# A change to a kernel

A Trainium2 kernel in raw Bass. Each change is traced through the code before it is run; then its result is given, and at the end why.

## The inputs

From the reference program:

~~~python
kernel_name = 'mk_flamingo_gated_d1_seqx_r4_b1c8b3'
~~~

The reference program's inputs, by name, type and shape:

~~~text
x: float32 [16, 128, 512]
ctx_512: float32 [16, 128, 128]
g_xattn: float32 [1]
g_ffn: float32 [1]
L0_ffn_w_gate: float32 [2048, 512]
L0_ffn_w_up: float32 [2048, 512]
L0_ffn_w_down: float32 [512, 2048]
~~~

## The kernel

This version passes the check below. Parts that the changes do not touch are left out, as marked.

~~~python
from contextlib import ExitStack
import concourse.bass as bass
from concourse import mybir
F32 = mybir.dt.float32
BF16 = mybir.dt.bfloat16
ALU = mybir.AluOpType
ACT = mybir.ActivationFunctionType
AX_X = mybir.AxisListType.X
P = 128
NB = 16
E = 512
NKV, G, D = 8, 4, 16
NH = NKV * G
HALF = NH // 2
ROWS = 2 * D
SLOT = 32
QUARTERS = 4
LEAD = 7
CHUNK = 4
I = 2048
NC = I // P
NJ = E // P
UB = 4
NU = NB // UB
UT = UB * P
T8 = P // NC
NG = UT // T8
NCH = 12
GS = 3
CH = 2048
EPS = 1e-5
MAGIC = 12582912.0
C_E = float(E) ** -0.5
C_I = float(I) ** -0.5
QMAX = 127.0
class Index:
    def __init__(self, reg, const, stride=1):
        self.reg, self.const, self.stride = reg, const, stride
    def __add__(self, k):
        return Index(self.reg, self.const + k, self.stride)
    def times(self, m, add=0):
        if self.reg is None:
            return m * self.const + add
        return self.reg * (m * self.stride) + (m * self.const + add)
def reach(eng, sem, value):
    if not isinstance(value, int) or value > 0:
        eng.wait_ge(sem, value)
def reach_apart(eng, past, *pairs):
    values = [v if isinstance(v, int) else eng.to_reg(v) for _, v in pairs]
    eng.wait_ge(past, 1)
    for (sem, _), v in zip(pairs, values):
        reach(eng, sem, v)
def flamingo_block(nc, x, k_t, v, w, gates, ident, had, had16, g_mask, g_mask_t, t_mask, out):
    with ExitStack() as ctx:
        def sb(name, shape, dt):
            return ctx.enter_context(nc.sbuf_tensor(name, shape, dt))
        sems = {}
        def sem(name):
            if name not in sems:
                sems[name] = ctx.enter_context(nc.semaphore(name))
            return sems[name]
        ps = ctx.enter_context(nc.psum_tensor("ps", [P, 8, 512], F32))
        x_all = sb("x_all", [P, NB, E], F32)
        wst = sb("wst", [P, 25600], F32)
        reg = sb("reg", [P, 16384], F32)
# ... lines 66 to 69 left out
        def w_chunk(c):
            return wst[:, bass.ds(c * CH + 1024, CH)]
        def w_half(c, h):
            return wst[:, bass.ds(c * CH + (1024 + h * (CH // 2)), CH // 2)]
        def t_chunk(c):
            return tern[:, bass.ds(c * CH, CH)]
        at = [0]
        def carve(cols):
            at[0] += cols
            return reg[:, at[0] - cols:at[0]]
# ... lines 80 to 96 left out
        X = wst[:, 12288:20480].rearrange("p (g c t) -> p g c t", g=NG, c=NC)
        q1_t = wst[:, 20480:21504].bitcast(BF16).rearrange("p (j t) -> p j t", j=NJ)
        gs = [wst[:, 21504 + 512 * i:22016 + 512 * i] for i in range(GS)]
        q_int = wst[:, 23040:23552]
        xn, bf, xn_t = (wst[:, 23552 + 512 * i:24064 + 512 * i] for i in range(3))
        s_row = wst[:, 25088:25600]
        Y = reg[:, 0:8192].rearrange("p (g a) -> p g a", g=NG)
        Z = reg[:, 8192:16384].rearrange("p (g a) -> p g a", g=NG)
        q_z = reg[:, 0:4096].bitcast(BF16).rearrange("p (g a) -> p g a", g=NG)
        q2_t = reg[:, 8192:12288].bitcast(BF16).rearrange("p (c t) -> p c t", c=NC)
        q2_last = wst[:, 12288:16384].bitcast(BF16).rearrange("p (c t) -> p c t", c=NC)
        below = scratch4k[:, :].bitcast(BF16)
        ident_f = sb("ident_f", [P, P], F32)
        ident_b = sb("ident_b", [P, P], BF16)
        had_f = sb("had_f", [P, P], F32)
        had16_f = sb("had16_f", [P, P], F32)
        ones_f = sb("ones_f", [P, P], F32)
        gm = sb("gm", [P, NG + 3 * (P // T8)], F32)
        gmt = sb("gmt", [NG, UB, P], F32)
        t8m = sb("t8m", [P, T8], F32)
# ... lines 117 to 133 left out
        q_sc = diag[0:NG, :].rearrange("g (c t) -> g c t", c=NC)
        m8u = sb("m8u", [P, T8], F32)
        q_b = sb("q_b", [P, 512], BF16)
        su = sb("su", [NG, 2, T8], F32)
        mz = sb("mz", [P, NG], F32)
        cz = sb("cz", [NG, 6, T8], F32)
        z_sc = sb("z_sc", [P, NG], F32)
        f_sel = sb("f_sel", [P, UB, T8], F32)
        f_tok = sb("f_tok", [P, UB], F32)
        C_BANKS = 2
        M_BANK = ps[:, 7, 0:256].bitcast(BF16)
        FIRST_TURN, FIRST_HAD, SECOND_TURN = (2, 5, 8, 11), (4, 6, 9, 12), (6, 9, 12, 15)
        LAST_DVE, LAST_ACT, LAST_POOL = (0, 3, 5), (1, 7), (2, 4, 6)
        TURN_BANKS, LAST_BANKS = (4, 5), (4, 5, 0, 1)
        FRONTS = {13: (0,), 14: (1,), 15: (2, 3)}
        FIRST_BANKS = (1, 4)
        G_BANKS = (0, 2)
        U_BANKS = (1, 3, 6)
        T_BANK = ps[:, 7, :]
        O_BANK = ps[:, 6, :]
        block = ctx.enter_context(nc.Block())
        def attention(step, middle=None):
            for b in range(-4, 17):
                step(b, "sums" if 1 <= b <= 6 else "ternary" if 7 <= b <= 12 else None)
                if b == 6 and middle:
                    middle()
        def exists(n):
            return 0 <= n < NB
        @block.sync
        def _(sp):
            def load_keys(c):
                for kv in range(NKV):
                    i, a = kv % 4, kv // 4
                    sp.dma_start(kpad[c % 2][32 * i + D * a:32 * i + D * a + D, :, a, :],
                                 k_t.rearrange("(d k) (b t) -> k d b t", k=NKV, b=NB)[kv, :, CHUNK * c:CHUNK * c + CHUNK, :]
                                 ).then_inc(sem(f"k_in{c % 2}"), 16)
            def load_values(c):
                sp.dma_start(v_raw.rearrange("p (b n) -> p b n", b=CHUNK),
                             v[CHUNK * c:CHUNK * c + CHUNK].rearrange("b t n -> t b n")).then_inc(sem("v_in"), 16)
            def load_x(c):
                sp.dma_start(x_all[:, 4 * c:4 * c + 4, :],
                             x[4 * c:4 * c + 4].rearrange("b t e -> t b e")).then_inc(sem(f"x_in{c}"), 16)
            sp.dma_start(x_all[:, 0, :], x[0]).then_inc(sem("x_zero"), 16)
            sp.dma_start(ident_f[:, :], ident).then_inc(sem("ident_in"), 16)
            sp.wait_ge(sem("k_zero"), 1)
            load_keys(0)
            sp.dma_start(x_all[:, 1:4, :], x[1:4].rearrange("b t e -> t b e")).then_inc(sem("x_in0"), 16)
            load_values(0)
            for dst, src in ((graw, gates), (had_f, had), (had16_f, had16), (t8m, t_mask)):
                sp.dma_start(dst[:, :], src).then_inc(sem("const_in"), 16)
            sp.dma_start(gm[:, :], g_mask).then_inc(sem("const_in"), 16)
            sp.dma_start(gmt[:, :, :], g_mask_t).then_inc(sem("const_in"), 16)
            sp.wait_ge(sem("k_zero"), 2)
            load_keys(1)
            load_x(1)
            sp.wait_ge(sem("v_set"), 1)
            load_values(1)
            load_x(2)
            load_x(3)
            for c in (2, 3):
                sp.wait_ge(sem("cols_done"), QUARTERS * CHUNK * (c - 1))
                load_keys(c)
                sp.wait_ge(sem("v_set"), c)
                load_values(c)
            def store(u):
                for tb in range(UB):
                    reach_apart(sp, sem("x_zero"), (sem("out_done"), u.times(UB, tb + 1)))
                    sp.dma_start(out[u.times(UB, tb)], x_all[:, u.times(UB, tb), :]).then_inc(sem("stored"), 16)
            with sp.Fori(0, NU) as i:
                store(Index(i, 0))
            sp.wait_ge(sem("stored"), 16 * NB)
# ... lines 205 to 218 left out
            def rsqrt(n, ready, done, par):
                reach(pool, sem(ready), n.times(1, 1))
                pool.tensor_tensor(rstd[:, par:par + 1], ve[:, par:par + 1], mhalf[:, :],
                                   ALU.pow).then_inc(sem(done), 1)
            def rsqrt_q(n):
                if not exists(n):
                    return
                pool.wait_ge(sem("ve_done"), n + 1)
                pool.tensor_tensor(rstd[:, n % 2:n % 2 + 1], ve[:, n % 2:n % 2 + 1], mhalf[:, :],
                                   ALU.pow).then_inc(sem("rs_done"), 1)
            def place_values(c):
                pool.wait_ge(sem("v_in"), 16 * (c + 1))
                reach(pool, sem("pv_done"), 2 * CHUNK * (c - 1))
                pool.tensor_copy(v_pad[c % 2][:, :, :, 0:D].rearrange("p b k d -> p (b k) d"),
                                 v_raw.rearrange("p (m d) -> p m d", d=D)).then_inc(sem("v_set"), 1)
# ... lines 234 to 251 left out
            def add_attention(n, kvh):
                if not exists(n):
                    return
                pool.wait_ge(sem("fin_done"), 2 * n + kvh + 1)
                xv = x_all[:, n, :].rearrange("p (d h) -> p d h", d=D)[:, :, HALF * kvh:HALF * kvh + HALF]
                pool.tensor_tensor(xv, xv, att[kvh], ALU.add).then_inc(sem(f"x1_done{kvh}"), 1)
            def step(b, weights):
                split_max(b + 1)
                add_attention(b - 1, 0)
                add_attention(b - 1, 1)
                rsqrt_q(b + 4)
                if b in (-1, 0, 4, 8):
                    place_values((b + 4) // 4)
                for tb in FRONTS.get(b, ()):
                    rsqrt(Index(None, tb), "f_ve", "f_rs", 2)
            attention(step)
            def rsqrt4(u):
                for tb in range(UB):
                    rsqrt(Index(u.reg, UB * u.const + tb, UB) if u.reg is not None else Index(None, UB * u.const + tb),
                          "f_ve", "f_rs", 2)
            def scale(u, pieces=range(8)):
                reach(pool, sem("c_sc"), u.times(1, 1))
                for p in pieces:
                    z = Z[:, 8 * p:8 * p + 8, :]
                    sc = z_sc[:, 8 * p:8 * p + 8].unsqueeze(2).broadcast_to([P, 8, P])
                    pool.tensor_tensor(z, z, sc, ALU.mult).then_inc(sem("z_scaled"), 1)
# ... lines 278 to 282 left out
        def _(pe):
# ... lines 284 to 287 left out
            def strip(i):
                return slice(32 * i, 32 * i + ROWS)
# ... lines 290 to 329 left out
            def turn_out(n, kvh):
# ... lines 331 to 344 left out
                for g in range(G):
                    last = pe.transpose(T_BANK[:, P * g:P * g + P], o_t[kvh][:, P * g:P * g + P], ident_f[:, :])
                last.then_inc(sem("to_done"), 1)
            def turn_max(n):
                if not exists(n):
# ... lines 350 to 355 left out
                for g in range(G):
                    last = pe.transpose(M_BANK[:, P * g:P * g + P], m_parts[:, P * g:P * g + P], ident_b[:, :])
                last.then_inc(sem("tm_done"), 1)
            def turn_queries(n):
                if not exists(n):
# ... lines 361 to 366 left out
                for j in range(NJ):
                    last = pe.transpose(T_BANK[:, P * j:P * j + P], q_norm[n % 2][:, P * j:P * j + P], ident_f[:, :])
                last.then_inc(sem("tq_done"), 1)
            def step(b, weights):
                quarter(b, 0)
# ... lines 372 to 385 left out
            def middle():
                pe.wait_ge(sem("abs_done"), 2 * NCH)
                pe.wait_ge(sem("qt_done"), 10)
                pe.matmul(T_BANK[:, 0:2 * NCH], ones_f[:, :], part[:, :], start=True, stop=True).then_inc(sem("wsum_pe"), 1)
            def first_turn(n, xn=xn):
                reach(pe, sem("f_b2"), n.times(2, 2))
                reach(pe, sem("f_xt"), n.times(1))
                for j in range(NJ):
                    last = pe.transpose(ps[:, 0, P * j:P * j + P], xn[:, P * j:P * j + P], ident_f[:, :])
                last.then_inc(sem("f_t1"), 1)
            def first_had(n, bank=1):
                reach(pe, sem("f_xt"), n.times(1, 1))
                reach(pe, sem("f_qf"), n.times(1, 0 if bank == 1 and n.reg is not None else -1))
                for j in range(NJ):
                    last = pe.matmul(ps[:, bank, P * j:P * j + P], xn_t[:, P * j:P * j + P], had_f[:, :],
                                     start=True, stop=True)
                last.then_inc(sem("f_h"), 1)
            def second_turn(n, tb):
                reach(pe, sem("f_qb"), n.times(1, 1))
                reach(pe, sem("f_q1"), n.times(1))
                for j in range(NJ):
                    pe.transpose(ps[:, 2, 64 * j:64 * j + 64].bitcast(BF16), q_b[:, P * j:P * j + P], ident_b[:, :])
# ... lines 408 to 416 left out
            def batch(u, tb):
                return Index(u.reg, UB * u.const + tb, UB)
            def quantise_input(u, step):
                for tb in range(UB):
                    if step == FIRST_TURN[tb]:
                        first_turn(batch(u, tb))
                    if step == FIRST_HAD[tb]:
                        first_had(batch(u, tb))
                    if step == SECOND_TURN[tb]:
                        second_turn(batch(u, tb), tb)
            def gate_up(u, chain=None):
                reach(pe, sem("f_q1"), u.times(UB, UB))
                reach(pe, sem("f_sg"), u.times(UB, UB))
                reach(pe, sem("f_su"), u.times(1, 1))
                for ob in range(NC):
                    for m, name, banks, used in ((0, "g_done", G_BANKS, "gs_done"), (1, "u_done", U_BANKS, "h_done")):
                        n = len(banks)
                        if ob >= n:
                            pe.wait_ge(sem(used), u.times(NC, ob + 1 - n))
                        elif chain is not None and banks[ob] > 5:
                            pe.wait_ge(sem("z_out"), chain.times(16, 16))
                        for j in range(NJ):
                            last = pe.matmul(ps[:, banks[ob % n], :], tern_gu[:, m, j, P * ob:P * ob + P],
                                             q1_t[:, j, :], start=(j == 0), stop=(j == NJ - 1))
                        last.then_inc(sem(name), 1)
                    if chain is not None and ob >= 12:
                        turn(chain, ob - 12)
                    if chain is not None and ob == 2:
                        reach_apart(pe, sem("ones_set"),
                                    (sem("mz_done"), chain.times(4, 4)),
                                    (sem("y_out"), chain.times(16, 16)))
                        pe.transpose(ps[0:NG, 4, 0:P], mz[:, :], ident_f[:, :]).then_inc(sem("c_t1"), 1)
                    if chain is not None and ob == 5:
                        chain_back(chain)
            def chain_back(u):
                reach_apart(pe, sem("ones_set"), (sem("c_qs"), u.times(2, 2)))
                pe.transpose(ps[:, 5, 0:NG], diag[0:NG, :], ident_f[0:NG, 0:NG])
                for tb in range(UB):
                    last = pe.matmul(ps[:, 5, NG + T8 * tb:NG + T8 * tb + T8], gmt[:, tb, :], cz[:, 4, :],
                                     start=True, stop=True)
                last.then_inc(sem("c_t2"), 1)
            def transform(u, nxt):
                reach(pe, sem("h_done"), u.times(NC, NC))
                for s in range(17):
                    if s < 16:
                        if s > 1:
                            pe.wait_ge(sem("y_out"), u.times(16, s - 1))
                        for k in range(4):
                            last = pe.matmul(ps[:, 4 + s % 2, P * k:P * k + P],
                                             X[:, 4 * s + k, :, :].rearrange("p c t -> p (c t)"), had_f[:, :],
                                             start=True, stop=True)
                        last.then_inc(sem("a2_done"), 1)
                    if s > 0:
                        reach(pe, sem("y_out"), u.times(16, s))
                        if s > 2:
                            pe.wait_ge(sem("z_out"), u.times(16, s - 2))
                        elif s == 1:
                            pe.wait_ge(sem("su_kept"), u.times(1, 1))
                        pe.matmul(ps[:, 6 + (s - 1) % 2, :], had16_f[:, :],
                                  Y[:, 4 * s - 4:4 * s, :].rearrange("p g a -> p (g a)"),
                                  start=True, stop=True).then_inc(sem("b2_done"), 1)
                    if nxt is not None:
                        quantise_input(nxt, s)
            def turn(u, p, banks=TURN_BANKS):
                if p == 0:
                    reach(pe, sem("c_rd"), u.times(1, 1))
                reach(pe, sem("rounded"), u.times(8, p + 1))
                if p >= len(banks):
                    pe.wait_ge(sem("q2_done"), u.times(8, p + 1 - len(banks)))
                for k in range(8):
                    last = pe.transpose(ps[:, banks[p % len(banks)], 64 * k:64 * k + 64].bitcast(BF16),
                                        q_z[:, 8 * p + k, :], ident_b[:, :])
                last.then_inc(sem("t3_done"), 1)
            def down(u, tb, q2_t):
                reach(pe, sem("q2_done"), u.times(8, 2 * tb + 2))
                if tb > 1:
                    pe.wait_ge(sem("out_done"), u.times(UB, tb - 1))
                for c in range(NC):
                    last = pe.matmul(ps[:, 6 + tb % 2, :], q2_t[:, c, P * tb:P * tb + P], tern_d[:, c, :],
                                     start=(c == 0), stop=(c == NC - 1))
                last.then_inc(sem("d_done"), 1)
            def project(u):
                turn(u, 4)
                reach(pe, sem("h_done"), u.times(NC, 2 * NC - 1))
                down(u, 0, q2_t)
                turn(u, 5)
                turn(u, 6)
                down(u, 1, q2_t)
                turn(u, 7)
                down(u, 2, q2_t)
                down(u, 3, q2_t)
            def project_last(u):
                for p in range(4):
                    turn(u, p, LAST_BANKS)
                for tb in range(UB):
                    down(u, tb, q2_last)
                    for p in (2 * tb + 4, 2 * tb + 5):
                        if p < 8:
                            turn(u, p, LAST_BANKS)
# ... lines 516 to 518 left out
                if tb + 1 < UB:
                    first_turn(Index(None, tb + 1), xn_first[tb + 1])
                second_turn(Index(None, tb - 1), tb - 1)
            second_turn(Index(None, UB - 1), UB - 1)
            pe.wait_ge(sem("oev_done"), 2 * NB)
            pe.wait_ge(sem("fin_done"), 2 * NB)
            pe.wait_ge(sem("tern_done"), NCH)
            pe.wait_ge(sem("odd_done"), 2 * NCH)
            gate_up(Index(None, 0))
            with pe.Fori(0, NU - 1) as i:
                transform(Index(i, 0), Index(i, 1))
                gate_up(Index(i, 1), Index(i, 0))
                project(Index(i, 0))
            last_u = Index(None, NU - 1)
            transform(last_u, None)
            pe.wait_ge(sem("mz_done"), last_u.times(4, 5))
            pe.transpose(ps[0:NG, 4, 0:P], mz[:, :], ident_f[:, :]).then_inc(sem("c_t1"), 1)
            chain_back(last_u)
            project_last(last_u)
        @block.scalar
        def _(act):
            act.wait_ge(sem("ident_in"), 16)
            act.copy(ident_b[:, :], ident_f[:, :]).then_inc(sem("identb_set"), 1)
            def exp(n, j):
                if not exists(n):
                    return
                c = QUARTERS * n + j
                act.wait_ge(sem("cols_done"), c + 1)
                reach(act, sem("pv_done"), 2 * n + j // 2 - 1)
                bank = C_BANKS + 2 * (j % 2)
                act.activation(probs[:, 2 * j:2 * j + 2, :], ps[:, bank:bank + 2, :], ACT.Exp,
                               scale=D ** -0.5).then_inc(sem("exp_done"), 1)
            def copy_out(n, kvh):
                if not exists(n):
                    return
                act.wait_ge(sem("pv_done"), 2 * n + kvh + 1)
                reach(act, sem("to_done"), 2 * n + kvh - 1)
                act.copy(o_t[kvh], O_BANK).then_inc(sem("oev_done"), 1)
            def copy_max(n):
                if not exists(n):
                    return
                act.wait_ge(sem("tm_done"), n + 1)
                reach(act, sem("cols_done"), QUARTERS * (n - 1))
                act.copy(m_t[n % 2], M_BANK).then_inc(sem("mt_done"), 1)
            def copy_queries(n):
                if not exists(n):
                    return
                act.wait_ge(sem("tq_done"), n + 1)
                reach(act, sem("cols_done"), QUARTERS * (n - 2))
                act.copy(q_t[n % 3], T_BANK).then_inc(sem("qt_done"), 1)
            PLACES = (1, 2, 3, 3)
            def pieces(b, weights, place):
                for k, at in enumerate(PLACES):
                    if weights and at == place:
                        piece(b, weights, k)
# ... lines 574 to 618 left out
            def feed_first(n):
                reach(act, sem("f_t1"), n.times(1, 1))
                reach(act, sem("f_h"), n.times(1))
                act.copy(xn_t, ps[:, 0, :]).then_inc(sem("f_xt"), 1)
            def feed_second(n, tb):
                reach(act, sem("f_t2"), n.times(1, 1))
                act.copy(q1_t[:, :, P * tb:P * tb + P],
                         ps[:, 2, 0:256].bitcast(BF16).rearrange("p (j t) -> p j t", j=NJ)).then_inc(sem("f_q1"), 1)
                act.copy(s_row[:, P * tb:P * tb + P], ps[:, 3, 0:P]).then_inc(sem("f_sg"), 1)
            act.wait_ge(sem("mhalf_set"), 2)
            attention(step)
            def silu(u, ob):
                reach(act, sem("gs_done"), u.times(NC, ob + 1))
                g = gs[ob % GS]
                act.activation(g, g, ACT.Silu).then_inc(sem("silu_done"), 1)
            def batch(u, tb):
                return Index(u.reg, UB * u.const + tb, UB)
            def input_pieces(u, s):
                for tb in range(UB):
                    if s == FIRST_TURN[tb]:
                        feed_first(batch(u, tb))
                    if s == SECOND_TURN[tb]:
                        feed_second(batch(u, tb), tb)
            def evacuate(u, nxt):
                for s in range(18):
                    if s < 16:
                        reach(act, sem("a2_done"), u.times(16, s + 1))
                        act.copy(Y[:, 4 * s:4 * s + 4, :].rearrange("p g a -> p (g a)"),
                                 ps[:, 4 + s % 2, :]).then_inc(sem("y_out"), 1)
                    if 0 < s < 17:
                        reach(act, sem("b2_done"), u.times(16, s))
                        act.copy(Z[:, 4 * s - 4:4 * s, :].rearrange("p g a -> p (g a)"),
                                 ps[:, 6 + (s - 1) % 2, :]).then_inc(sem("z_out"), 1)
                    if nxt is not None:
                        input_pieces(nxt, s)
            def turned(u, p, q2_t, banks=TURN_BANKS):
                if p == 0 and u.reg is not None:
                    reach(act, sem("rounded"), u.times(8, 4))
                reach(act, sem("t3_done"), u.times(8, p + 1))
                act.copy(q2_t[:, :, 64 * p:64 * p + 64].rearrange("p c (g t) -> p g c t", g=8),
                         ps[:, banks[p % len(banks)], :].bitcast(BF16).rearrange("p (g c t) -> p g c t", g=8, c=NC)
                         ).then_inc(sem("q2_done"), 1)
            for tb in range(UB):
                if 0 < tb < UB - 1:
                    feed_first(Index(None, tb + 1))
                feed_second(Index(None, tb), tb)
            for ob in range(NC):
                silu(Index(None, 0), ob)
            with act.Fori(0, NU - 1) as i:
                evacuate(Index(i, 0), Index(i, 1))
                for ob in range(NC):
                    silu(Index(i, 1), ob)
                    if ob >= 12:
                        turned(Index(i, 0), ob - 12, q2_t)
                for p in range(4, 8):
                    turned(Index(i, 0), p, q2_t)
                act.wait_ge(sem("d_done"), Index(i, 0).times(UB, UB))
            last_u = Index(None, NU - 1)
            evacuate(last_u, None)
            act.wait_ge(sem("c_sc"), NU)
            for p, then in zip(LAST_ACT, ((0, 1), (2, 3, 4, 5, 6, 7))):
                for g in range(8 * p, 8 * p + 8):
                    last = act.activation(Z[:, g, :], Z[:, g, :], ACT.Copy, scale=z_sc[:, g:g + 1])
                last.then_inc(sem("last_act"), 1)
                for q in then:
                    turned(last_u, q, q2_last, LAST_BANKS)
        @block.vector
        def _(dve):
# ... lines 687 to 697 left out
            def statistics(n, names, par):
                dve.bn_stats(st[:, :], x_all[:, n.times(1), :]).then_inc(sem(names[0]), 1)
                reach_apart(dve, sem("tanh_done"), (sem(names[0]), n.times(1, 1)))
                dve.bn_aggr(mv[:, par, :], st[:, :]).then_inc(sem(names[1]), 1)
                dve.wait_ge(sem(names[1]), n.times(1, 1))
                dve.tensor_scalar(ve[:, par:par + 1], mv[:, par, 1:2], EPS, None, ALU.add).then_inc(sem(names[2]), 1)
            def normalise(n, dst, rs, done, par):
                dve.wait_ge(sem(rs), n.times(1, 1))
                dve.tensor_scalar(dst, x_all[:, n.times(1), :], mv[:, par, 0:1], rstd[:, par:par + 1],
                                  ALU.subtract, ALU.mult).then_inc(sem(done), 1)
            def statistics_q(n):
                if not exists(n):
# ... lines 710 to 714 left out
                par = n % 2
                dve.bn_stats(st[:, :], x_all[:, n, :]).then_inc(sem("bn_done"), 1)
                dve.wait_ge(sem("bn_done"), n + 1)
                dve.bn_aggr(mv[:, par, :], st[:, :]).then_inc(sem("mv_done"), 1)
                dve.wait_ge(sem("mv_done"), n + 1)
                dve.tensor_scalar(ve[:, par:par + 1], mv[:, par, 1:2], EPS, None, ALU.add).then_inc(sem("ve_done"), 1)
            def normalise_q(n):
                if not exists(n):
                    return
                par = n % 2
                dve.wait_ge(sem("rs_done"), n + 1)
                reach(dve, sem("tq_done"), n - 1)
                dve.tensor_scalar(q_norm[par].rearrange("p (m a d) -> p m a d", a=2, d=D),
                                  x_all[:, n, :].rearrange("p (d a m) -> p m a d", d=D, a=2),
                                  mv[:, par, 0:1], rstd[:, par:par + 1], ALU.subtract, ALU.mult).then_inc(sem("qn_done"), 1)
            def maximum(n, k):
                if not exists(n):
# ... lines 732 to 739 left out
            def finish(n, kvh):
# ... lines 741 to 747 left out
                dve.scalar_tensor_tensor(att[kvh], t[:, 0:D, :], tg[:, 0:1], r_sum[:, kvh, :].unsqueeze(1).broadcast_to([P, D, HALF]),
                                         ALU.mult, ALU.mult).then_inc(sem("fin_done"), 1)
            def step(b, weights):
                maximum(b + 1, 3)
# ... lines 752 to 770 left out
            def middle():
                dve.wait_ge(sem("wsum_pe"), 1)
                dve.tensor_reduce(wsum[:, :], T_BANK[:, 0:2 * NCH].rearrange("p (m c) -> p m c", m=3),
                                  AX_X, ALU.add).then_inc(sem("wsum_done"), 1)
                dve.wait_ge(sem("wsum_done"), 1)
                dve.tensor_scalar(wsc[:, :], wsum[:, :], 1.0 / (E * I), EPS, ALU.mult, ALU.max).then_inc(sem("wsc_done"), 1)
                dve.wait_ge(sem("wsc_done"), 1)
                dve.tensor_scalar(th[:, 0, :], wsc[:, :], 0.5, None, ALU.mult).then_inc(sem("th_done"), 1)
                dve.tensor_scalar(th[:, 1, :], wsc[:, :], -0.5, None, ALU.mult).then_inc(sem("th_done"), 1)
                dve.tensor_scalar(wsd_tg[:, :], wsc[:, 2:3], tg[:, 1:2], 1.0 / QMAX, ALU.mult, ALU.mult
                                  ).then_inc(sem("th_done"), 1)
# ... lines 782 to 784 left out
            def lower(t):
                n = 2 * t
                dve.tensor_scalar(below, w_chunk(n), th[:, 1, n // 4:n // 4 + 1], None, ALU.is_lt
                                  ).then_inc(sem("tern_done"), 1)
            def upper(t):
                n = 2 * t
                dve.wait_ge(sem("tern_done"), 2 * t + 1)
                reach(dve, sem("odd_done"), 4 * (t // 2))
                dve.scalar_tensor_tensor(t_chunk(n), w_chunk(n), th[:, 0, n // 4:n // 4 + 1], below, ALU.is_gt,
                                         ALU.subtract).then_inc(sem("tern_done"), 1)
            def batch(u, tb):
                return Index(u.reg, UB * u.const + tb, UB)
            def front(n, xn=xn):
                statistics(n, ("f_bn", "f_mv", "f_ve"), 2)
                if n.reg is not None:
                    dve.wait_ge(sem("f_t1"), n.times(1))
                normalise(n, xn, "f_rs", "f_ap", 2)
                dve.wait_ge(sem("f_ap"), n.times(1, 1))
                h = E // 2
                dve.tensor_tensor(bf[:, 0:h], xn[:, 0:h], xn[:, h:E], ALU.add).then_inc(sem("f_b1"), 1)
                dve.tensor_tensor(bf[:, h:E], xn[:, 0:h], xn[:, h:E], ALU.subtract).then_inc(sem("f_b1"), 1)
                dve.wait_ge(sem("f_b1"), n.times(2, 2))
                b4 = bf.rearrange("p (a b c) -> p a b c", a=2, b=2)
                x4 = xn.rearrange("p (a b c) -> p a b c", a=2, b=2)
                dve.tensor_tensor(x4[:, :, 0, :], b4[:, :, 0, :], b4[:, :, 1, :], ALU.add).then_inc(sem("f_b2"), 1)
                dve.tensor_tensor(x4[:, :, 1, :], b4[:, :, 0, :], b4[:, :, 1, :], ALU.subtract).then_inc(sem("f_b2"), 1)
            def back(n, tb, u, bank=1):
                reach(dve, sem("f_h"), n.times(1, 1))
                dve.tensor_reduce(f_max[:, 0:1], ps[:, bank, :], AX_X, ALU.max, apply_absolute_value=True
                                  ).then_inc(sem("f_c"), 1)
                dve.wait_ge(sem("f_c"), n.times(5, 1))
                dve.tensor_scalar(f_max[:, 1:2], f_max[:, 0:1], C_E, EPS, ALU.mult, ALU.max).then_inc(sem("f_c"), 1)
                dve.wait_ge(sem("f_c"), n.times(5, 2))
                dve.reciprocal(f_max[:, 2:3], f_max[:, 1:2]).then_inc(sem("f_c"), 1)
                dve.tensor_scalar(f_max[:, 4:6], wsc[:, 0:2], f_max[:, 1:2], 1.0 / QMAX, ALU.mult, ALU.mult
                                  ).then_inc(sem("f_c"), 1)
                dve.wait_ge(sem("f_c"), n.times(5, 4))
                dve.tensor_scalar(f_max[:, 3:4], f_max[:, 2:3], QMAX * C_E, None, ALU.mult).then_inc(sem("f_c"), 1)
                dve.wait_ge(sem("f_c"), n.times(5, 5))
                dve.tensor_scalar(q_int, ps[:, bank, :], f_max[:, 3:4], MAGIC, ALU.mult, ALU.add
                                  ).then_inc(sem("f_qf"), 1)
                dve.wait_ge(sem("f_qf"), n.times(1, 1))
                reach(dve, sem("f_t2"), n.times(1))
                dve.tensor_scalar(q_b[:, :], q_int, MAGIC, None, ALU.subtract).then_inc(sem("f_qb"), 1)
                dve.tensor_scalar(diag[:, :], ident_f[:, :], f_max[:, 4:5], None, ALU.mult).then_inc(sem("f_dg"), 1)
                dve.tensor_scalar(m8u[:, :], t8m[:, :], f_max[:, 5:6], None, ALU.mult).then_inc(sem("f_dg"), 1)
                if tb == UB - 1:
                    reach(dve, sem("f_t2"), n.times(1, 1))
                    reach(dve, sem("f_sg"), n.times(1, 1))
                    dve.tensor_reduce(su[:, 0, :], ps[0:NG, 3, P:P + UB * T8].rearrange("g (b t) -> g t b", b=UB),
                                      AX_X, ALU.add).then_inc(sem("f_su"), 1)
            def inputs(u, peaks_of):
                front(batch(u, 0))
                for tb in range(UB):
                    if tb + 1 < UB:
                        front(batch(u, tb + 1))
                    back(batch(u, tb), tb, u)
                    if tb > 0:
                        peak(peaks_of, tb - 1)
            def gate(u, ob):
                reach(dve, sem("g_done"), u.times(NC, ob + 1))
                reach(dve, sem("h_done"), u.times(NC, ob + 1 - GS))
                dve.tensor_tensor(gs[ob % GS], ps[:, G_BANKS[ob % 2], :], s_row, ALU.mult).then_inc(sem("gs_done"), 1)
            def hidden(u, ob):
                reach(dve, sem("silu_done"), u.times(NC, ob + 1))
                reach(dve, sem("u_done"), u.times(NC, ob + 1))
                dve.tensor_tensor(X[:, :, ob, :], ps[:, U_BANKS[ob % 3], :].rearrange("p (g t) -> p g t", g=NG),
                                  gs[ob % GS].rearrange("p (g t) -> p g t", g=NG), ALU.mult).then_inc(sem("h_done"), 1)
            def keep_scales(u):
                dve.wait_ge(sem("f_su"), u.times(1, 1))
                dve.tensor_copy(su[:, 1, :], su[:, 0, :]).then_inc(sem("su_kept"), 1)
                dve.wait_ge(sem("su_kept"), u.times(1, 1))
            def peak(u, q):
                peak_of(u, 16 * q, 16 * q + 16)
            def peak_of(u, g0, g1):
                reach(dve, sem("z_out"), u.times(16, g1 // 4))
                dve.tensor_reduce(mz[:, g0:g1], Z[:, g0:g1, :], AX_X, ALU.max,
                                  apply_absolute_value=True).then_inc(sem("mz_done"), 1)
            def chain(u):
                c = sem("c_step")
                dve.wait_ge(sem("c_t1"), u.times(1, 1))
                dve.tensor_reduce(cz[:, 0, :], ps[0:NG, 4, 0:P].rearrange("g (c t) -> g t c", c=NC), AX_X, ALU.max
                                  ).then_inc(c, 1)
                dve.wait_ge(c, u.times(5, 1))
                dve.tensor_tensor(cz[:, 1, :], cz[:, 0, :], su[:, 1, :], ALU.mult).then_inc(c, 1)
                dve.wait_ge(c, u.times(5, 2))
                dve.tensor_scalar(cz[:, 2, :], cz[:, 1, :], C_I, EPS, ALU.mult, ALU.max).then_inc(c, 1)
                dve.wait_ge(c, u.times(5, 3))
                dve.reciprocal(cz[:, 3, :], cz[:, 2, :]).then_inc(c, 1)
                dve.tensor_scalar(cz[:, 4, :], cz[:, 2, :], wsd_tg[0:NG, :], None, ALU.mult).then_inc(sem("c_qs"), 1)
                dve.wait_ge(c, u.times(5, 4))
                dve.tensor_tensor(cz[:, 5, :], cz[:, 3, :], su[:, 1, :], ALU.mult).then_inc(c, 1)
                dve.wait_ge(c, u.times(5, 5))
                dve.tensor_scalar(q_sc[:, :, :], cz[:, 5, :].unsqueeze(1).broadcast_to([NG, NC, T8]), QMAX * C_I, None,
                                  ALU.mult).then_inc(sem("c_qs"), 1)
            def chain_end(u):
                dve.wait_ge(sem("c_t2"), u.times(1, 1))
                dve.tensor_copy(z_sc[:, :], ps[:, 5, 0:NG]).then_inc(sem("c_sc"), 1)
                dve.tensor_tensor(f_sel[:, :, :], ps[:, 5, NG:NG + UB * T8].rearrange("p (b t) -> p b t", b=UB),
                                  t8m[:, :].unsqueeze(1).broadcast_to([P, UB, T8]), ALU.mult).then_inc(sem("c_rd"), 1)
                dve.wait_ge(sem("c_rd"), u.times(1, 1))
                dve.tensor_reduce(f_tok[:, :], f_sel[:, :, :], AX_X, ALU.add).then_inc(sem("c_f"), 1)
            def rounding(u, p):
                if p == 0:
                    dve.wait_ge(sem("b2_done"), u.times(16, 16))
                dve.wait_ge(sem("z_scaled"), u.times(8, p + 1))
                dve.tensor_scalar(q_z[:, 8 * p:8 * p + 8, :], Z[:, 8 * p:8 * p + 8, :], MAGIC, MAGIC,
                                  ALU.add, ALU.subtract).then_inc(sem("rounded"), 1)
            def outputs(u):
                dve.wait_ge(sem("c_f"), u.times(1, 1))
                for tb in range(UB):
                    dve.wait_ge(sem("d_done"), u.times(UB, tb + 1))
                    xv = x_all[:, u.times(UB, tb), :]
                    dve.scalar_tensor_tensor(xv, ps[:, 6 + tb % 2, :], f_tok[:, tb:tb + 1], xv, ALU.mult, ALU.add
                                             ).then_inc(sem("out_done"), 1)
            attention(step, middle)
            for tb in range(1, UB):
                back(Index(None, tb), tb, Index(None, 0), FIRST_BANKS[tb % 2])
            dve.wait_ge(sem("x1_done0"), NB)
            dve.wait_ge(sem("x1_done1"), NB)
            def gates_and_chain(u, prev):
                reach(dve, sem("a2_done"), u.times(16))
                for ob in range(NC):
                    gate(u, ob)
                    if ob > 0:
                        hidden(u, ob - 1)
                    if prev is not None:
                        if ob == 0:
                            peak(prev, 3)
                        if ob == 3:
                            chain(prev)
                        if ob == 6:
                            chain_end(prev)
                        if ob >= 9:
                            rounding(prev, ob - 9)
                hidden(u, NC - 1)
                if prev is not None:
                    rounding(prev, 7)
            gates_and_chain(Index(None, 0), None)
            with dve.Fori(0, NU - 1) as i:
                keep_scales(Index(i, 0))
                inputs(Index(i, 1), Index(i, 0))
                gates_and_chain(Index(i, 1), Index(i, 0))
                outputs(Index(i, 0))
            u = Index(None, NU - 1)
            keep_scales(u)
            for q in range(3):
                peak(u, q)
            peak_of(u, 48, 60)
            peak_of(u, 60, 64)
            chain(u)
            chain_end(u)
            dve.wait_ge(sem("c_sc"), NU)
            for p in range(8):
                z = Z[:, 8 * p:8 * p + 8, :]
                if p in LAST_DVE:
                    dve.tensor_tensor(z, z, z_sc[:, 8 * p:8 * p + 8].unsqueeze(2).broadcast_to([P, 8, P]),
                                      ALU.mult).then_inc(sem("last_dve"), 1)
                    dve.wait_ge(sem("last_dve"), LAST_DVE.index(p) + 1)
                elif p in LAST_ACT:
                    dve.wait_ge(sem("last_act"), LAST_ACT.index(p) + 1)
                else:
                    dve.wait_ge(sem("z_scaled"), u.times(8, LAST_POOL.index(p) + 1))
                if p == 0:
                    dve.wait_ge(sem("b2_done"), u.times(16, 16))
                dve.tensor_scalar(q_z[:, 8 * p:8 * p + 8, :], z, MAGIC, MAGIC,
                                  ALU.add, ALU.subtract).then_inc(sem("rounded"), 1)
            outputs(u)
def _features(a):
    s = a.shape[:-1]
    n = len(s)
    a = a.reshape(s + (2, 4, G, D))
    return a.transpose(tuple(range(n)) + (n + 3, n, n + 2, n + 1)).reshape(s + (E,))
def _features_back(a):
    s = a.shape[:-1]
    n = len(s)
    a = a.reshape(s + (D, 2, G, 4))
    return a.transpose(tuple(range(n)) + (n + 1, n + 3, n + 2, n)).reshape(s + (E,))
def _hadamard(np, n):
    h = np.ones((1, 1), np.float32)
    while h.shape[0] < n:
        h = np.block([[h, h], [h, -h]])
    return h
def kernel(**inputs):
# ... lines 969 to 994 left out
    args = [nc.dram_tensor(n, a.shape, mybir.dt.from_np(a.dtype), kind="ExternalInput").ap()
            for n, a in arrays.items()]
    out = nc.dram_tensor("out", (NB, P, E), F32, kind="ExternalOutput").ap()
# ... lines 998 to 1001 left out
~~~

## The check

Each version is built for the chip and then run in the instruction-level simulator with its race detector on. The run must end, and the outputs must be finite and agree with the reference within bounds. A version can fail by a data race, a semaphore race, a deadlock, NaN or inf, wrong values, a read of memory that it has not written, or a refusal by the build. The simulator fills memory that was never written with NaN and refuses most reads of bytes that still belong to an earlier tile.

## Change 1, to the kernel above

~~~diff
--- before.py
+++ after.py
@@ -104,6 +104,7 @@
         Z = reg[:, 8192:16384].rearrange("p (g a) -> p g a", g=NG)
         q_z = reg[:, 0:4096].bitcast(BF16).rearrange("p (g a) -> p g a", g=NG)
         q2_t = reg[:, 8192:12288].bitcast(BF16).rearrange("p (c t) -> p c t", c=NC)
+        q2_kept = reg[:, 4096:8192].bitcast(BF16).rearrange("p (c t) -> p c t", c=NC)
         q2_last = wst[:, 12288:16384].bitcast(BF16).rearrange("p (c t) -> p c t", c=NC)
         below = scratch4k[:, :].bitcast(BF16)
         ident_f = sb("ident_f", [P, P], F32)
@@ -140,11 +141,15 @@
         z_sc = sb("z_sc", [P, NG], F32)
         f_sel = sb("f_sel", [P, UB, T8], F32)
         f_tok = sb("f_tok", [P, UB], F32)
+        f_tok_last = sb("f_tok_last", [P, UB], F32)
         C_BANKS = 2
         M_BANK = ps[:, 7, 0:256].bitcast(BF16)
         FIRST_TURN, FIRST_HAD, SECOND_TURN = (2, 5, 8, 11), (4, 6, 9, 12), (6, 9, 12, 15)
         LAST_DVE, LAST_ACT, LAST_POOL = (0, 3, 5), (1, 7), (2, 4, 6)
         TURN_BANKS, LAST_BANKS = (4, 5), (4, 5, 0, 1)
+        RING = 8
+        KEPT_OUT = {0: 1, 2: 2, 5: 3}
+        KEPT_BANKS = {6: 0, 7: 1}
         FRONTS = {13: (0,), 14: (1,), 15: (2, 3)}
         FIRST_BANKS = (1, 4)
         G_BANKS = (0, 2)
@@ -395,7 +400,7 @@
                 last.then_inc(sem("f_t1"), 1)
             def first_had(n, bank=1):
                 reach(pe, sem("f_xt"), n.times(1, 1))
-                reach(pe, sem("f_qf"), n.times(1, 0 if bank == 1 and n.reg is not None else -1))
+                reach(pe, sem("f_qf"), n.times(1, 0 if bank == 1 and (n.reg is not None or n.const >= UB) else -1))
                 for j in range(NJ):
                     last = pe.matmul(ps[:, bank, P * j:P * j + P], xn_t[:, P * j:P * j + P], had_f[:, :],
                                      start=True, stop=True)
@@ -455,7 +460,7 @@
                     last = pe.matmul(ps[:, 5, NG + T8 * tb:NG + T8 * tb + T8], gmt[:, tb, :], cz[:, 4, :],
                                      start=True, stop=True)
                 last.then_inc(sem("c_t2"), 1)
-            def transform(u, nxt):
+            def transform(u, nxt, ring=16):
                 reach(pe, sem("h_done"), u.times(NC, NC))
                 for s in range(17):
                     if s < 16:
@@ -473,10 +478,12 @@
                         elif s == 1:
                             pe.wait_ge(sem("su_kept"), u.times(1, 1))
                         pe.matmul(ps[:, 6 + (s - 1) % 2, :], had16_f[:, :],
-                                  Y[:, 4 * s - 4:4 * s, :].rearrange("p g a -> p (g a)"),
+                                  Y[:, 4 * ((s - 1) % ring):4 * ((s - 1) % ring) + 4, :].rearrange("p g a -> p (g a)"),
                                   start=True, stop=True).then_inc(sem("b2_done"), 1)
                     if nxt is not None:
                         quantise_input(nxt, s)
+                    elif s in (1, 2):
+                        turn_kept(s + 5)
             def turn(u, p, banks=TURN_BANKS):
                 if p == 0:
                     reach(pe, sem("c_rd"), u.times(1, 1))
@@ -487,9 +494,19 @@
                     last = pe.transpose(ps[:, banks[p % len(banks)], 64 * k:64 * k + 64].bitcast(BF16),
                                         q_z[:, 8 * p + k, :], ident_b[:, :])
                 last.then_inc(sem("t3_done"), 1)
+            def turn_kept(p):
+                pe.wait_ge(sem("rounded"), 8 * (NU - 2) + p + 1)
+                for k in range(8):
+                    last = pe.transpose(ps[:, KEPT_BANKS[p], 64 * k:64 * k + 64].bitcast(BF16),
+                                        q_z[:, 8 * p + k, :], ident_b[:, :])
+                last.then_inc(sem("t3_done"), 1)
             def down(u, tb, q2_t):
                 reach(pe, sem("q2_done"), u.times(8, 2 * tb + 2))
                 if tb > 1:
+                    pe.wait_ge(sem("out_done"), u.times(UB, tb - 1))
+                elif q2_t is q2_kept:
+                    pe.wait_ge(sem("z_out"), 16 * NU - 1 + tb)
+                elif q2_t is q2_last:
                     pe.wait_ge(sem("out_done"), u.times(UB, tb - 1))
                 for c in range(NC):
                     last = pe.matmul(ps[:, 6 + tb % 2, :], q2_t[:, c, P * tb:P * tb + P], tern_d[:, c, :],
@@ -525,15 +542,24 @@
             pe.wait_ge(sem("tern_done"), NCH)
             pe.wait_ge(sem("odd_done"), 2 * NCH)
             gate_up(Index(None, 0))
-            with pe.Fori(0, NU - 1) as i:
+            with pe.Fori(0, NU - 2) as i:
                 transform(Index(i, 0), Index(i, 1))
                 gate_up(Index(i, 1), Index(i, 0))
                 project(Index(i, 0))
-            last_u = Index(None, NU - 1)
-            transform(last_u, None)
+            kept_u, last_u = Index(None, NU - 2), Index(None, NU - 1)
+            transform(kept_u, last_u)
+            gate_up(last_u, kept_u)
+            turn(kept_u, 4)
+            turn(kept_u, 5)
+            transform(last_u, None, RING)
+            down(kept_u, 0, q2_kept)
             pe.wait_ge(sem("mz_done"), last_u.times(4, 5))
+            pe.wait_ge(sem("y_out"), last_u.times(16, 16))
             pe.transpose(ps[0:NG, 4, 0:P], mz[:, :], ident_f[:, :]).then_inc(sem("c_t1"), 1)
+            down(kept_u, 1, q2_kept)
             chain_back(last_u)
+            down(kept_u, 2, q2_kept)
+            down(kept_u, 3, q2_kept)
             project_last(last_u)
         @block.scalar
         def _(act):
@@ -639,11 +665,13 @@
                         feed_first(batch(u, tb))
                     if s == SECOND_TURN[tb]:
                         feed_second(batch(u, tb), tb)
-            def evacuate(u, nxt):
+            def evacuate(u, nxt, ring=16):
                 for s in range(18):
                     if s < 16:
                         reach(act, sem("a2_done"), u.times(16, s + 1))
-                        act.copy(Y[:, 4 * s:4 * s + 4, :].rearrange("p g a -> p (g a)"),
+                        if s >= ring:
+                            act.wait_ge(sem("b2_done"), u.times(16, s - ring + 1))
+                        act.copy(Y[:, 4 * (s % ring):4 * (s % ring) + 4, :].rearrange("p g a -> p (g a)"),
                                  ps[:, 4 + s % 2, :]).then_inc(sem("y_out"), 1)
                     if 0 < s < 17:
                         reach(act, sem("b2_done"), u.times(16, s))
@@ -651,6 +679,8 @@
                                  ps[:, 6 + (s - 1) % 2, :]).then_inc(sem("z_out"), 1)
                     if nxt is not None:
                         input_pieces(nxt, s)
+                    elif s in (2, 3):
+                        turned_kept(s + 4)
             def turned(u, p, q2_t, banks=TURN_BANKS):
                 if p == 0 and u.reg is not None:
                     reach(act, sem("rounded"), u.times(8, 4))
@@ -658,13 +688,18 @@
                 act.copy(q2_t[:, :, 64 * p:64 * p + 64].rearrange("p c (g t) -> p g c t", g=8),
                          ps[:, banks[p % len(banks)], :].bitcast(BF16).rearrange("p (g c t) -> p g c t", g=8, c=NC)
                          ).then_inc(sem("q2_done"), 1)
+            def turned_kept(p):
+                act.wait_ge(sem("t3_done"), 8 * (NU - 2) + p + 1)
+                act.copy(q2_kept[:, :, 64 * p:64 * p + 64].rearrange("p c (g t) -> p g c t", g=8),
+                         ps[:, KEPT_BANKS[p], :].bitcast(BF16).rearrange("p (g c t) -> p g c t", g=8, c=NC)
+                         ).then_inc(sem("q2_done"), 1)
             for tb in range(UB):
                 if 0 < tb < UB - 1:
                     feed_first(Index(None, tb + 1))
                 feed_second(Index(None, tb), tb)
             for ob in range(NC):
                 silu(Index(None, 0), ob)
-            with act.Fori(0, NU - 1) as i:
+            with act.Fori(0, NU - 2) as i:
                 evacuate(Index(i, 0), Index(i, 1))
                 for ob in range(NC):
                     silu(Index(i, 1), ob)
@@ -673,8 +708,17 @@
                 for p in range(4, 8):
                     turned(Index(i, 0), p, q2_t)
                 act.wait_ge(sem("d_done"), Index(i, 0).times(UB, UB))
-            last_u = Index(None, NU - 1)
-            evacuate(last_u, None)
+            kept_u, last_u = Index(None, NU - 2), Index(None, NU - 1)
+            evacuate(kept_u, last_u)
+            for ob in range(NC):
+                silu(last_u, ob)
+                if ob == 12:
+                    act.wait_ge(sem("rounded"), kept_u.times(8, 4))
+                if ob >= 12:
+                    turned(kept_u, ob - 12, q2_kept)
+            turned(kept_u, 4, q2_kept)
+            turned(kept_u, 5, q2_kept)
+            evacuate(last_u, None, RING)
             act.wait_ge(sem("c_sc"), NU)
             for p, then in zip(LAST_ACT, ((0, 1), (2, 3, 4, 5, 6, 7))):
                 for g in range(8 * p, 8 * p + 8):
@@ -796,7 +840,7 @@
                 return Index(u.reg, UB * u.const + tb, UB)
             def front(n, xn=xn):
                 statistics(n, ("f_bn", "f_mv", "f_ve"), 2)
-                if n.reg is not None:
+                if n.reg is not None or n.const >= UB:
                     dve.wait_ge(sem("f_t1"), n.times(1))
                 normalise(n, xn, "f_rs", "f_ap", 2)
                 dve.wait_ge(sem("f_ap"), n.times(1, 1))
@@ -877,7 +921,7 @@
                 dve.wait_ge(c, u.times(5, 5))
                 dve.tensor_scalar(q_sc[:, :, :], cz[:, 5, :].unsqueeze(1).broadcast_to([NG, NC, T8]), QMAX * C_I, None,
                                   ALU.mult).then_inc(sem("c_qs"), 1)
-            def chain_end(u):
+            def chain_end(u, f_tok=f_tok):
                 dve.wait_ge(sem("c_t2"), u.times(1, 1))
                 dve.tensor_copy(z_sc[:, :], ps[:, 5, 0:NG]).then_inc(sem("c_sc"), 1)
                 dve.tensor_tensor(f_sel[:, :, :], ps[:, 5, NG:NG + UB * T8].rearrange("p (b t) -> p b t", b=UB),
@@ -890,13 +934,15 @@
                 dve.wait_ge(sem("z_scaled"), u.times(8, p + 1))
                 dve.tensor_scalar(q_z[:, 8 * p:8 * p + 8, :], Z[:, 8 * p:8 * p + 8, :], MAGIC, MAGIC,
                                   ALU.add, ALU.subtract).then_inc(sem("rounded"), 1)
-            def outputs(u):
+            def output(u, tb, f_tok=f_tok):
+                dve.wait_ge(sem("d_done"), u.times(UB, tb + 1))
+                xv = x_all[:, u.times(UB, tb), :]
+                dve.scalar_tensor_tensor(xv, ps[:, 6 + tb % 2, :], f_tok[:, tb:tb + 1], xv, ALU.mult, ALU.add
+                                         ).then_inc(sem("out_done"), 1)
+            def outputs(u, f_tok=f_tok):
                 dve.wait_ge(sem("c_f"), u.times(1, 1))
                 for tb in range(UB):
-                    dve.wait_ge(sem("d_done"), u.times(UB, tb + 1))
-                    xv = x_all[:, u.times(UB, tb), :]
-                    dve.scalar_tensor_tensor(xv, ps[:, 6 + tb % 2, :], f_tok[:, tb:tb + 1], xv, ALU.mult, ALU.add
-                                             ).then_inc(sem("out_done"), 1)
+                    output(u, tb, f_tok)
             attention(step, middle)
             for tb in range(1, UB):
                 back(Index(None, tb), tb, Index(None, 0), FIRST_BANKS[tb % 2])
@@ -921,19 +967,24 @@
                 if prev is not None:
                     rounding(prev, 7)
             gates_and_chain(Index(None, 0), None)
-            with dve.Fori(0, NU - 1) as i:
+            with dve.Fori(0, NU - 2) as i:
                 keep_scales(Index(i, 0))
                 inputs(Index(i, 1), Index(i, 0))
                 gates_and_chain(Index(i, 1), Index(i, 0))
                 outputs(Index(i, 0))
-            u = Index(None, NU - 1)
+            kept_u, u = Index(None, NU - 2), Index(None, NU - 1)
+            keep_scales(kept_u)
+            inputs(u, kept_u)
+            gates_and_chain(u, kept_u)
             keep_scales(u)
             for q in range(3):
                 peak(u, q)
             peak_of(u, 48, 60)
             peak_of(u, 60, 64)
             chain(u)
-            chain_end(u)
+            dve.wait_ge(sem("c_f"), NU - 1)
+            output(kept_u, 0)
+            chain_end(u, f_tok_last)
             dve.wait_ge(sem("c_sc"), NU)
             for p in range(8):
                 z = Z[:, 8 * p:8 * p + 8, :]
@@ -949,7 +1000,9 @@
                     dve.wait_ge(sem("b2_done"), u.times(16, 16))
                 dve.tensor_scalar(q_z[:, 8 * p:8 * p + 8, :], z, MAGIC, MAGIC,
                                   ALU.add, ALU.subtract).then_inc(sem("rounded"), 1)
-            outputs(u)
+                if p in KEPT_OUT:
+                    output(kept_u, KEPT_OUT[p])
+            outputs(u, f_tok_last)
 def _features(a):
     s = a.shape[:-1]
     n = len(s)
~~~

### Trace

1. Hunks, in order.
- `q2_kept`: a bf16 view of `reg` columns 4096:8192.
- `f_tok_last`: a new [P, 4] tile; constants `RING`, `KEPT_OUT`, `KEPT_BANKS`.
- `first_had`: the `f_qf` offset condition also covers constants >= UB.
- `transform`: `ring` indexes the `Y` read; with `nxt` None, steps 1 and 2 call `turn_kept`.
- `turn_kept`: transposes `q_z` pieces 6 and 7 into banks 0 and 1.
- `down`: bank 6/7 waits on `z_out` or `out_done` for the first two blocks.
- PE main: loop of NU-2 trips, then kept unit (2) and last unit (3) by hand.
- ACT: ring in `evacuate`, `turned_kept`, unrolled tail.
- DVE: `front` condition, `chain_end`, `output`/`outputs` with a choice of `f_tok`, unrolled tail.

2. Size and shape of the new view. 4096 fp32 words are 8192 bf16, which is 16 x 512, so `"p (c t)"` with c=16 holds. `f_tok_last` adds 16 bytes a partition. It is written by `chain_end(u, f_tok_last)`, and `outputs` waits `c_f` at 4 before reading it. `output(kept_u, 0)` reads the old `f_tok` after `c_f >= 3`. Closed.

3. Overlap of `q2_kept` with `Y`. It covers `Y` groups 32 to 63. For unit 2 these are read by the second-stage matmuls of steps 9 to 16. ACT waits `b2_done` up to 48 in `evacuate(kept_u, last_u)` before any `turned(kept_u, ...)`, so the writes follow those reads. In unit 3 `Y` uses slots 0 to 7 only, `reg` 0:4096. No collision.

4. Ring over `q_z`. `q_z` piece p occupies words 512p to 512p+512, exactly ring slot p. Could ACT overwrite piece 6 before PE reads it? ACT runs `turned_kept(6)` at s=2, waiting `t3_done` 8*2+7=23, and `turned_kept(7)` at s=3 waiting 24. Slots 6 and 7 are written at s=6 and 7. Slots 0 to 5 follow `turned(kept_u, 0..5)`, which waited `t3_done` 17 to 22. Slot reuse at s=8 waits `b2_done` 48+1, the reader of slot 0. Closed.

5. `Z`. ACT writes unit 3's `Z[0:4]` at s=1. The `rounded` wait at `ob == 12` is 8*2+4=20, so pieces 0 to 3 have been rounded. Pieces 4 to 7 are overwritten from s=9, after `turned_kept(7)`, whose producer waited `rounded` 24. Closed.

6. Banks 0 and 1 for `turn_kept`. Their last readers are `gate` at ob 14 (bank 0) and `hidden` at ob 15 (bank 1). `transform(last_u)` starts with `h_done` at 64, which follows both on DVE. `project_last` reuses the banks after `down(kept_u, ...)` has waited `q2_done` 24. Closed.

7. Banks 4 and 5 on entering `transform(last_u, None, RING)`. The PE lines are:
`turn(kept_u, 4)`, `turn(kept_u, 5)`, `transform(last_u, None, RING)`.
`TURN_BANKS` is (4, 5), so piece 4 goes to bank 4 and piece 5 to bank 5. ACT empties them with `turned(kept_u, 4, q2_kept)` and `turned(kept_u, 5, q2_kept)`, raising `q2_done` to 21 and 22.
The next PE writes are first-stage matmuls into `ps[:, 4 + s % 2, ...]`: s=0 is bank 4, s=1 is bank 5.
Is either held until ACT has read it? `turn(kept_u, 4)` waits `q2_done` 16+3=19 and `turn(kept_u, 5)` waits 20: pieces 2 and 3 only. In `transform`, the `y_out` wait stands under `if s > 1`, so steps 0 and 1 have none of their own.

8. The only remaining wait at s=0 is `reach(pe, sem("h_done"), u.times(NC, NC))`, value 64. Can it carry ACT's reads indirectly? The 64th increment is `hidden(u, 15)` on DVE, which waits `silu_done` 64 and `u_done` 64. On ACT the order is `silu(last_u, 15)`, then `turned` 3, then 4, then 5. Thus `silu_done` 64 precedes all three copies. `u_done` comes from PE's gate/up matmuls, before `turn(kept_u, 3)`.
The DVE work before `hidden(u, 15)` is `gate(15)`, `hidden(14)` and `rounding(prev, 6)`, whose waits are `g_done`, `h_done`, silu and up counts, and `z_scaled`, the pool's count. No printed wait there carries `q2_done` 21.

9. Bank 5 at s=1: before its matmul PE has only executed s=0 after `h_done`. The `su_kept` wait comes later in that step, in the `if s > 0` part, and is a DVE count. ACT's own `a2_done` 49 wait orders ACT after PE, the opposite direction.
In the old code the entry was safe: `project` did `turn(u, 6)` and `turn(u, 7)`, waiting `q2_done` 5 and 6 of the unit, and `down` waited 8. The new tail moves both remaining turns inside the transform and all `down` calls after it, so those waits go with them. The s=0 matmul can overwrite bank 4, and the s=1 matmul bank 5, while ACT still copies pieces 4 and 5. The Trainium skill's PSUM page calls a TensorE write against a ScalarE read of one bank and quadrant a collision that the hardware does not arbitrate.

10. Later waits, briefly. `down(kept_u, 0)` waits `z_out` 63: the last bank 6 second-stage output is index 14, evacuated as the 63rd. Block 1 waits 64. `down(last_u, 0)` waits `out_done` 11, the kept block 2 on bank 6; block 1 waits 12. The `c_t1` transpose into bank 4 waits `y_out` 64, covering bank 5 also.

11. Cycles in the tail. DVE `chain(u)` needs `c_t1`, issued by PE after `down(kept_u, 0)`, whose waits are `q2_done` 18 and `z_out` 63. `output(kept_u, 0)` needs `d_done` 9, already issued. `down(kept_u, 2)` needs `out_done` 9, and `down(kept_u, 3)` needs 10, given after DVE rounds piece 0; that needs `c_sc`, available after `chain_back`. Pieces 1 and 2 need `last_act` 1 and the pool, neither of which needs PE beyond this point as printed (the pool's tail is left out). No cycle appears.

12. Weighing. Ring, views, counts and tail order hold. The missing edge of steps 7 to 9 exists on every schedule: nothing printed orders `turned(kept_u, 4)` and `turned(kept_u, 5)` before the first two matmuls of the last transform. Whether the bytes actually clash depends on timing, since DVE rounds another piece meanwhile, but a race detector that checks ordering should report it. The forecast is a data race on PSUM banks 4 and 5, ScalarE read against TensorE write.

Verdict before the run: it fails with a data race (chance of passing: 10 in 100).

### Result

The version failed with a data race.

~~~text
PsumBankConflict: PSUM bank conflict (core 0): PE WRITE(ps) and the earlier Activation READ(ps) both use PSUM bank 4, partitions 0-31, and nothing orders them: the earlier instruction is Activation instruction #419 and engine PE is only synchronized with Activation instructions through #418.
Prior Instruction I-4424 : ACT TensorCopy wait:S[t3_done]>=21 out=[dt.bfloat16@reg_set+8448:[[32768, 128], [8, 8], [512, 16], [1, 8]]] in=[dt.bfloat16@ps_set+4096:[[8192, 128], [1, 1024]]]  update:S[q2_done]++1
Current Instruction I-3128 :  PE Matmult wait:S[h_done]>=64 out=[dt.float32@ps_set+2048:[[4096, 128], [1, 128]]] in=[dt.float32@had_f_set:[[128, 128], [1, 128]], dt.float32@wst_set+12288:[[25600, 128], [1, 128]]] start_tensor_calc=True stop_tensor_calc=True tile_size=(128, 128) tile_position=(0, 0) 
~~~

## Trying a fix

Steps 7 to 9 found this: the PE matmul waiting `h_done` >= 64 is first-stage step 0 in bank 4, and ACT #419, waiting `t3_done` >= 21, is `turned(kept_u, 4, q2_kept)`. Step 1 has the same gap with piece 5. PE must wait `q2_done` 21, then 22.

~~~diff
--- before.py
+++ after.py
@@ -467,4 +467,6 @@
                         if s > 1:
                             pe.wait_ge(sem("y_out"), u.times(16, s - 1))
+                        elif nxt is None:
+                            pe.wait_ge(sem("q2_done"), 8 * (NU - 2) + 5 + s)
                         for k in range(4):
                             last = pe.matmul(ps[:, 4 + s % 2, P * k:P * k + P],
~~~

Only the last transform has `nxt` None, and its steps 0 and 1 now wait for the copies that raise `q2_done` to 21 and 22. Both copies need only turns that PE issued earlier, and ACT makes them before `evacuate(last_u, None, RING)`, so no cycle arises. No count or space changes. What remains is a second fault in the unrolled tail or in left-out lines, such as the rest of `second_turn` with a constant index; a pass is likely. Chance of passing: 87 in 100.

The patched version passed the check.

The patched version passed, so no later fault shows in this check; it was not run on a chip. The patch cures the fault: each first write to banks 4 and 5 now waits for that bank's own copy. It holds each step only behind the copy out of its own bank: step 0 may still run beside the copy of piece 5 out of bank 5. The bank 5 half was not tested alone, and the printed code shows no other place to mend.

## Why change 1 failed

The deciding rule is in the message and in the Trainium skill's PSUM page: a TensorE write beside a ScalarE read of one bank and quadrant is not arbitrated, so software has to order the two. Before the change, `down` in `project` waited for all eight `q2_done` increments of the unit ahead of the next `transform`. A chip could report a collision or copy wrong data; not run.

The trace in hindsight. Steps 7 to 9 decided it and hold: they named bank 4, the copy of piece 4, the `h_done` 64 wait, and `q2_done` 19 and 20 as the nearest waits. Step 7 is loose in saying that step 1 has no `y_out` wait of its own: `reach(pe, sem("y_out"), u.times(16, s))` is one, but it comes after the bank 5 matmuls and closes nothing.

The result settles step 12's doubt whether the detector objects without a proven clash in time. Bank 5, which steps 9 and 12 also name, was not reached by the failing run; the patched version covers it with `q2_done` 22 at `s == 1`.

The tail order of steps 10 and 11 was not reached by the failing run either. Step 11 rested partly on the left-out pool tail; the patched version keeps the tail's order and ends.

To carry over. When a tail is unrolled and calls that carried waits move past a later stage, list every PSUM bank that another engine may still be reading on entry, and check that the stage's first write to it waits for that read, by the read's own count or by one raised only after it.
